# A change to a kernel

A Trainium2 kernel in raw Bass. Each change is traced through the code before it is run; then its result is given, and at the end why.

## The inputs

From the reference program:

~~~python
kernel_name = 'mk_flamingo_gated_d1_seqx_r8_08b214'
~~~

The reference program's inputs, by name, type and shape:

~~~text
x: float32 [1, 1024, 128]
ctx_1024: float32 [1, 6404, 128]
mask_Bx1xS2_ik0: int32 [1, 1, 6404]
g_xattn: float32 [1]
g_ffn: float32 [1]
L0_xattn_Wq: float32 [128, 128]
L0_xattn_bq: float32 [128]
L0_xattn_Wk: float32 [128, 128]
L0_xattn_bk: float32 [128]
L0_xattn_Wv: float32 [128, 128]
L0_xattn_bv: float32 [128]
L0_xattn_Wo: float32 [128, 128]
L0_xattn_bo: float32 [128]
L0_ffn_attn_norm_w: float32 [128]
L0_ffn_ffn_norm_w: float32 [128]
L0_ffn_qkv_w: float32 [128, 1536]
L0_ffn_qkv_b: float32 [1536]
L0_ffn_proj_w: float32 [1024, 128]
L0_ffn_proj_b: float32 [128]
L0_ffn_attn_sink: float32 [16]
L0_ffn_gate_w: float32 [128, 32]
L0_ffn_gate_b: float32 [32]
L0_ffn_W_up: float32 [32, 128, 256]
L0_ffn_W_down: float32 [32, 128, 128]
~~~

## The kernel

This version passes the check below. Parts that the changes do not touch are left out, as marked.

~~~python
from contextlib import ExitStack
import numpy as np
import concourse.bass as bass
from concourse import mybir
F32 = mybir.dt.float32
F32R = mybir.dt.float32r
BF16 = mybir.dt.bfloat16
I32 = mybir.dt.int32
U32 = mybir.dt.uint32
ALU = mybir.AluOpType
ACT = mybir.ActivationFunctionType
X = mybir.AxisListType.X
P = 128
S = 1024
D = 128
NT = S // P
SK = 6404
KC = 126
# ... lines 19 to 32 left out
NB = S // QB
QT = QB // P
NG = H // 4
HF = 16
KV = 4
DH = 64
# ... lines 39 to 63 left out
class Chain:
    def __init__(self, engine, sem):
        self.engine, self.sem, self.count = engine, sem, 0
    def __call__(self, instruction):
        self.count += 1
        instruction.then_inc(self.sem, 1)
        self.engine.wait_ge(self.sem, self.count)
def build(nc, a, out):
    with ExitStack() as root:
        sb_of, sem_of = {}, {}
        def sb(name, shape, dt=F32, ctx=root):
            return ctx.enter_context(nc.sbuf_tensor(name, shape, dt))
        def sem(name):
            return root.enter_context(nc.semaphore(name))
        ps = root.enter_context(nc.psum_tensor("ps", [P, 8, 512], F32))
        const = sb("const", [P, C_END])
        ident = const[:, C_ID:C_ID + P]
        x0 = sb("x0", [P, NT, D])
        x1 = sb("x1", [P, NT, D])
        stats = sb("stats", [P, NT, 6])
        mv = sb("mv", [P, NT, 2])
        st = sb("st", [P, 8, NT])
        gates = sb("gates", [P, 2])
        tanhs = sb("tanhs", [P, 2])
        k_dram = nc.dram_tensor("k_scratch", [NCE + 1, P, NP, KC], BF16).ap()
        v_dram = nc.dram_tensor("v_scratch", [NCE + 1, KC, H * (DK + 1)], F32).ap()
# ... lines 90 to 96 stand in the diff
        cs = sb("cs", [P, S])
        sinks = sb("sinks", [P, HF])
        wp = sb("wp", [P, HF * DH // P, D])
        bp = sb("bp", [P, D])
        norm2 = sb("norm2", [P, D])
        wg = sb("wg", [P, NE])
        bg = sb("bg", [P, NE])
        w_raw = sb("w_raw", [P, EB, 2 * FF + D])
        zeros = sb("zeros", [P, 512], BF16)
        in5, cs_in, sink_in, in7 = (sem(n) for n in ("in5", "cs_in", "sink_in", "in7"))
        expert_in = [sem(f"expert_in{n}") for n in range(EB)]
# ... lines 108 to 112 left out
        def moments(own, src, tiles):
            for t in tiles:
                last = nc.vector.bn_stats(stats[:, t, :], src[:, t, :])
            own(last)
            for t in tiles:
                last = nc.vector.bn_aggr(mv[:, t, :], stats[:, t, :])
            own(last)
        def layer_norm(own, root_is_ready, var_is_ready, src, dst):
            moments(own, src, range(NT))
            nc.vector.tensor_scalar(st[:, 2, :], mv[:, :, 1], EPS, None, ALU.add).then_inc(var_is_ready, 1)
            nc.vector.wait_ge(*root_is_ready)
            own(nc.vector.reciprocal(st[:, 4, :], st[:, 3, :]))
            for t in range(NT):
                last = nc.vector.tensor_scalar(dst[:, t, :], src[:, t, :], mv[:, t, 0:1], st[:, 4, t:t + 1],
                                               ALU.subtract, ALU.mult)
            own(last)
        def rms_scale(own, root_is_ready, src, dst, weight, done):
            nc.vector.wait_ge(*root_is_ready)
            own(nc.vector.reciprocal(st[:, 5, :], st[:, 3, :]))
            for t in range(NT):
                last = nc.vector.scalar_tensor_tensor(dst[:, t, :], src[:, t, :], st[:, 5, t:t + 1], weight[:, :],
                                                      ALU.mult, ALU.mult)
                if t % 4 == 3:
                    last.then_inc(done, 1)
        with ExitStack() as cross:
            q_all = sb("q_all", [P, 2, NP, S], BF16, cross)
# ... lines 139 to 151 left out
            qp = sb("qp", [P, 3, S], BF16, cross)
            qext = sb("qext", [EXT, S], BF16, cross)
            w_in, bk_in_ready, bk_ready, q_zero, q_written, q_loaded = (
                sem(n) for n in ("wkv_in", "bk_in_ready", "bk_ready", "q_zero", "q_written", "q_loaded"))
            chunk_in = [sem(f"chunk_in{n}") for n in range(2)]
            valid_in = [sem(f"valid_in{n}") for n in range(2)]
# ... lines 158 to 165 left out
            with ExitStack() as ph:
                xn = sb("xn", [P, NT, D], F32, ph)
                xT = sb("xT", [P, S], F32, ph)
                qf = sb("qf", [P, S], F32, ph)
                qr = sb("qr", [P, S], F32, ph)
# ... lines 171 to 176 left out
                consts_in, x_in, wq_in, mask_in, late_in = (sem(n) for n in
                                                             ("consts_in", "x_in", "wq_in", "mask_in", "late_in"))
                dve_own1, var_ready1, root_ready1, xn_ready, flag_ready, pos_ready = (
                    sem(n) for n in ("dve_own1", "var_ready1", "root_ready1", "xn_ready", "flag_ready", "pos_ready"))
                xt_in_psum, xt_ready, q_in_psum, q_parts_ready, tanh_ready, list_ready, q_ready = (
                    sem(n) for n in ("xt_in_psum", "xt_ready", "q_in_psum", "q_parts_ready", "tanh_ready",
                                     "list_ready", "q_ready"))
                q_high, q_mid, bk_step, ext_ready = (sem(n) for n in ("q_high", "q_mid", "bk_step", "ext_ready"))
# ... lines 185 to 188 left out
                def _(pool):
                    nc.gpsimd.memset(qext[:, :], 0.0)
                    nc.gpsimd.memset(bk[:, :, :].rearrange("p n r -> p (n r)").bitcast(F32), 0.0)
                    nc.gpsimd.memset(rows_m[:, :, :], 0.0).then_inc(ext_ready, 1)
                    pool.wait_ge(ext_ready, 1)
                    nc.gpsimd.memset(qext[0:3, :], 1.0).then_inc(ext_ready, 1)
                    for n, col in enumerate((C_BA, C_BB)):
                        pool.wait_ge(bk_step, 3 * n + 1)
                        nc.gpsimd.tensor_scalar(bk_sub[:, :, :], bk_high[:, :, :], const[0:5, col:col + 1], None,
                                                ALU.mult).then_inc(bk_step, 1)
                        pool.wait_ge(bk_step, 3 * n + 2)
                        nc.gpsimd.tensor_tensor((bk_in, bk)[n][0:5, :, :], bk_in[:, :, :], bk_sub[:, :, :], ALU.add
                                                ).then_inc((bk_step, bk_ready)[n], 1)
                    nc.gpsimd.memset(q_all[:, :, :, :].rearrange("p h n s -> p (h n s)").bitcast(F32), 0.0
                                     ).then_inc(q_zero, 1)
                @block.sync
                def _(sp):
# ... lines 206 to 223 left out
                    for half in range(2):
# ... lines 225 to 229 left out
                        sp.dma_start(q_dram[r:r + EXT, :, :],
                                     qext[:, :].unsqueeze(1).broadcast_to([EXT, NP, S])).then_inc(q_written, 16)
                @block.vector
                def _(dve):
# ... lines 234 to 248 left out
                    own(nc.vector.tensor_scalar(onehot[:, :], const[0:NC, C_IOTA:C_IOTA + NC],
                                                fl[:, 3:4], fl[:, 2:3], ALU.is_equal, ALU.mult))
# ... lines 251 to 255 left out
                    own(nc.vector.tensor_scalar(chunk_list[0:1, NCE + 1:NCE + 2], ps[0:1, 3, 0:1], -1.0, None,
                                                ALU.add))
# ... lines 258 to 262 left out
                    for n in range(2):
                        dve.wait_ge(q_in_psum, n + 1)
                        own(nc.vector.tensor_scalar(qf[:, 512 * n:512 * n + 512], ps[:, 6 + n, :], bq[:, 0:1],
                                                    float(DK) ** -0.5, ALU.add, ALU.mult))
                        nc.vector.engine_nop().then_inc(q_ready, 1)
                    for n in range(2):
                        r = slice(512 * n, 512 * n + 512)
                        dve.wait_ge(q_high, n + 1)
                        nc.vector.tensor_tensor(qr[:, r], qf[:, r], qp[:, 0, r], ALU.subtract).then_inc(q_ready, 1)
                    for n in range(2):
                        r = slice(512 * n, 512 * n + 512)
                        dve.wait_ge(q_mid, n + 1)
                        nc.vector.tensor_tensor(qp[:, 2, r], qr[:, r], qp[:, 1, r], ALU.subtract
                                                ).then_inc(q_parts_ready, 1)
                @block.scalar
                def _(act):
                    act.wait_ge(var_ready1, 1)
                    nc.scalar.activation(st[:, 3, :], st[:, 2, :], ACT.Sqrt).then_inc(root_ready1, 1)
                    act.wait_ge(bk_in_ready, 16)
                    act.wait_ge(consts_in, 16)
                    nc.scalar.copy(bk_high[:, :, :], bk_in[:, :, :]).then_inc(bk_step, 1)
                    act.wait_ge(bk_step, 3)
                    nc.scalar.copy(bk_high[:, :, :], bk_in[:, :, :]).then_inc(bk_step, 1)
                    for n in range(2):
                        act.wait_ge(q_ready, n + 1)
                        nc.scalar.copy(qp[:, 0, 512 * n:512 * n + 512], qf[:, 512 * n:512 * n + 512]
                                       ).then_inc(q_high, 1)
                    for n in range(2):
                        act.wait_ge(q_ready, n + 3)
                        nc.scalar.copy(qp[:, 1, 512 * n:512 * n + 512], qr[:, 512 * n:512 * n + 512]
                                       ).then_inc(q_mid, 1)
                    act.wait_ge(late_in, 64)
                    nc.scalar.activation(tanhs[:, :], gates[:, :], ACT.Tanh).then_inc(tanh_ready, 1)
                    act.wait_ge(tanh_ready, 1)
                @block.tensor
                def _(pe):
# ... lines 299 to 319 left out
            with ExitStack() as ph:
# ... lines 321 to 327 left out
                pool_passed = sem("pool_passed")
                sp_passed2, act_passed = sem("sp_passed2"), sem("act_passed")
                unmasked_ready, dve_own2 = sem("unmasked_ready"), sem("dve_own2")
                kv_written = [sem(f"kv_written{n}") for n in range(2)]
                masked, k_in_psum, v_in_psum, high_ready, rest_ready, mid_ready, k_ready, v_ready = (
                    sem(n) for n in ("masked", "k_in_psum", "v_in_psum", "high_ready", "rest_ready", "mid_ready",
# ... lines 334 to 340 left out
                def _(sp):
# ... lines 342 to 357 left out
                    for half in range(2):
                        r = slice(ROWS * half, ROWS * half + ROWS)
# ... lines 360 to 368 left out
                def _(pe):
                    n = pe.value_load(chunk_list[0:1, NCE:NCE + 1], min_val=1, max_val=NC)
                    pe.wait_ge(w_in, 48)
                    pe.wait_ge(bk_ready, 1)
                    def body(c, s):
                        pe.wait_ge(chunk_in[s], (c - s) * 16 + 32)
                        pe.wait_ge(v_ready, c + 1)
                        nc.tensor.matmul(ps[0:KC, 4 + s, 0:D], ctx_in[:, s, :], wv[:, :],
                                         start=True, stop=True).then_inc(v_in_psum, 1)
                        pe.wait_ge(masked, c + 1)
                        pe.wait_ge(rest_ready, c * 2 + 2)
                        for p in range(NP):
                            bank = ps[:, 2 * s + p // 4, KC * (p % 4):KC * (p % 4) + KC]
                            nc.tensor.matmul(bank, wk[:, p, :], ctx_m[:, s, :], start=True, stop=False)
                            last = nc.tensor.matmul(bank, bk[:, p, :], rows_m[:, s, :], start=False, stop=True)
                        last.then_inc(k_in_psum, 1)
                    each_chunk(pe, n, body)
                @block.scalar
                def _(act):
                    n = act.value_load(chunk_list[0:1, NCE:NCE + 1], min_val=1, max_val=NC)
                    def body(c, s):
                        act.wait_ge(k_in_psum, c + 1)
                        act.sem_inc(act_passed, 1)
                        act.wait_ge(rest_ready, c * 2 + 2)
                        nc.scalar.copy(flat(k_high, s), kbanks(s)).then_inc(high_ready, 1)
                        load_chunk(act, c + 2, s)
                        act.wait_ge(k_ready, c + 1)
                        for b in range(2):
                            act.wait_ge(rest_ready, c * 2 + (b + 5))
                            nc.scalar.copy(flat(k_mid, s)[:, b, :], flat(k_rest, s)[:, b, :]).then_inc(mid_ready, 1)
                    each_chunk(act, n, body)
                @block.gpsimd
                def _(pool):
                    n = pool.value_load(chunk_list[0:1, NCE:NCE + 1], min_val=1, max_val=NC)
                    pool.wait_ge(w_in, 48)
                    def body(c, s):
                        pool.wait_ge(chunk_in[s], (c - s) * 16 + 32)
                        pool.sem_inc(pool_passed, 1)
                        pool.wait_ge(rest_ready, c * 2 + 2)
                        pool.sem_inc(pool_passed, 1)
                        nc.gpsimd.tensor_scalar(unmasked[:, s, :], mask_b[:, s, :], 0.0, 0.0, ALU.is_equal,
                                                ALU.is_equal).then_inc(unmasked_ready, 1)
                        pool.wait_ge(unmasked_ready, c + 1)
                        nc.gpsimd.tensor_tensor(ctx_m[:, s, :], ctx_in[:, s, :], unmasked[:, s, :], ALU.mult)
                        nc.gpsimd.tensor_scalar(rows_m[0:5, s, :], unmasked[0:5, s, :], const[0:5, C_ROW4:C_ROW4 + 1],
                                                None, ALU.max).then_inc(masked, 1)
                    each_chunk(pool, n, body)
                @block.vector
                def _(dve):
# ... lines 418 to 422 left out
                    def body(c, s):
                        dve.wait_ge(high_ready, c + 1)
                        dve.wait_ge(k_ready, c + 2)
                        for b in range(2):
                            nc.vector.scalar_tensor_tensor(flat(k_rest, s)[:, b, :], flat(k_high, s)[:, b, :],
                                                           const[:, C_KA:C_KA + 1], kbanks(s)[:, b, :],
                                                           ALU.mult, ALU.add).then_inc(rest_ready, 1)
# ... lines 430 to 432 left out
                        nc.vector.scalar_tensor_tensor(vv[:, s, :, 0:DK],
# ... lines 434 to 436 left out
                                                       ALU.mult, ALU.add)
# ... lines 438 to 440 left out
                        for b in range(2):
                            dve.wait_ge(mid_ready, c * 2 + (b + 1))
                            last = nc.vector.scalar_tensor_tensor(flat(k_out, s)[:, b, :], flat(k_mid, s)[:, b, :],
                                                                  const[:, C_KB:C_KB + 1], flat(k_rest, s)[:, b, :],
                                                                  ALU.mult, ALU.add)
                        last.then_inc(k_ready, 1)
                    each_chunk(dve, n, body)
            with ExitStack() as ph:
# ... lines 449 to 460 left out
                dve_own3, zeros_ready, ends_in, sp_passed = (sem(n) for n in ("dve_own3", "zeros_ready", "ends_in",
                                                                             "sp_passed"))
                max_t, max_rows_ready, max_rows_in = sem("max_t"), sem("max_rows_ready"), sem("max_rows_in")
                oacc_saved = sem("oacc_saved")
# ... lines 465 to 477 left out
                def _(sp):
                    n = sp.value_load(chunk_list[0:1, NCE:NCE + 1], min_val=1, max_val=NC)
                    m = sp.value_load(chunk_list[0:1, NCE + 1:NCE + 2], min_val=0, max_val=NC - 1)
                    def load_k(dst, c, z):
                        sp.dma_start(dst, k_dram[bass.ds(c, 1)].rearrange("c r p k -> (c r) p k")).then_inc(z, 16)
                    def load_v(dst, c, z):
                        sp.dma_start(dst, v_dram[bass.ds(c, 1)].rearrange("c k n -> (c k) n")).then_inc(z, 16)
# ... lines 485 to 501 left out
                        if one:
                            sp.wait_ge(max_rows_ready, stage + 1)
                            for j in range(3):
                                for half in range(2):
                                    r = ROWS * half + ROW_MAX + j
                                    sp.dma_start(q_all[r:r + 1, half, :, QB * stage:QB * stage + QB],
                                                 neg_p[NP * half:NP * half + NP, j, :]).then_inc(max_rows_in, 16)
                    for s in range(EB):
                        load_expert(sp, s, s)
                    sp.wait_ge(max_rows_in, NB * 96)
                @block.gpsimd
# ... lines 513 to 519 stand in the diff
                    for dst, src in ((wp[:, :, :], a["proj_w"].rearrange("(f p) d -> p f d", p=P)),
                                     (bp[:, :], a["proj_b"].partition_broadcast(P)),
                                     (norm2[:, :], a["ffn_norm_w"].partition_broadcast(P)),
                                     (wg[:, :], a["gate_w"]), (bg[:, :], a["gate_b"].partition_broadcast(P))):
                        pool.dma_start(dst, src).then_inc(in7, 16)
                @block.tensor
                def _(pe):
                    n = pe.value_load(chunk_list[0:1, NCE:NCE + 1], min_val=1, max_val=NC)
                    m = pe.value_load(chunk_list[0:1, NCE + 1:NCE + 2], min_val=0, max_val=NC - 1)
                    pe.wait_ge(zeros_ready, 1)
                    pe.wait_ge(ends_in, 48)
# ... lines 531 to 611 left out
                def _(act):
# ... lines 613 to 616 left out
                    for stage in range(1, NB + 1):
# ... lines 618 to 634 left out
                        nc.scalar.copy(oacc[:, stage - 1, :, :].rearrange("p (b g) q -> p b (g q)", b=2),
                                       ps[:, AC:AC + 2, :]).then_inc(oacc_saved, 1)
                @block.vector
                def _(dve):
# ... lines 639 to 647 left out
                    for stage in range(NB):
# ... lines 649 to 667 left out
                        own(nc.vector.tensor_scalar(neg_f[:, :], ps[0:H, S1, 0:QB], -1.0, None, ALU.mult))
# ... lines 669 to 671 left out
                        own(nc.vector.tensor_tensor(neg_r[:, :], neg_f[:, :], neg_p[:, 0, :], ALU.subtract))
                        own(nc.vector.tensor_copy(neg_p[:, 1, :], neg_r[:, :]))
                        nc.vector.tensor_tensor(neg_p[:, 2, :], neg_r[:, :], neg_p[:, 1, :], ALU.subtract
# ... lines 675 to 677 left out
            with ExitStack() as ph:
                attn = sb("attn", [P, NT, D], F32, ph)
                attn_t = sb("attn_t", [P, S], F32, ph)
                recip = sb("recip", [P, 2, H], F32, ph)
                biased = sb("biased", [P, NT, D], F32, ph)
                heads_t, heads_free, attn_ready, at_in_psum, at_ready, y_in_psum, rec_ready = (
                    sem(n) for n in ("heads_t", "heads_free", "attn_ready", "at_in_psum", "at_ready",
                                     "y_in_psum", "rec_ready"))
                dve_own4 = sem("dve_own4")
                block = ph.enter_context(nc.Block())
                @block.tensor
                def _(pe):
# ... lines 690 to 710 left out
                def _(dve):
                    own = Chain(dve, dve_own4)
                    for t in range(NT):
# ... lines 714 to 717 left out
                        nc.vector.tensor_tensor(attn[:, t, :].rearrange("p (h d) -> p h d", d=DK), v[:, :, 0:DK],
                                                recip[:, t % 2, :].unsqueeze(2).broadcast_to([P, H, DK]),
                                                ALU.mult).then_inc(heads_free, 1)
# ... lines 721 to 723 left out
                    for n in range(2):
                        r = slice(4 * n, 4 * n + 4)
                        dve.wait_ge(y_in_psum, n + 1)
                        own(nc.vector.tensor_tensor(biased[:, r, :], ps[:, 4 + n, :].rearrange("p (t d) -> p t d", d=D),
                                                    bo[:, :].unsqueeze(1).broadcast_to([P, 4, D]), ALU.add))
                        own(nc.vector.scalar_tensor_tensor(
                            x1[:, r, :].rearrange("p t d -> p (t d)"), biased[:, r, :].rearrange("p t d -> p (t d)"),
                            tanhs[:, 0:1], x0[:, r, :].rearrange("p t d -> p (t d)"), ALU.mult, ALU.add))
        x2 = sb("x2", [P, NT, D])
        hT = sb("hT", [P, S])
        x3 = sb("x3", [P, NT, D])
        comb = sb("comb", [P, NT, NE])
        with ExitStack() as win:
            y_sb = sb("y_sb", [P, NT, HF * DH], F32, win)
            with ExitStack() as att:
                q_rot = sb("q_rot", [P, HF, S], F32, att)
                k_rot = sb("k_rot", [P, KV, S], F32, att)
# ... lines 741 to 759 stand in the diff
                                act.wait_ge(ks_psum, 2 * kv + n + 1)
                                nc.scalar.copy(k_rot[:, kv, 512 * n:512 * n + 512], ps[:, n, :]).then_inc(ks_free, 1)
                    @block.vector
# ... lines 763 to 775 stand in the diff
                                                    ps[:, 2 + m % 2, :].rearrange("p (t d) -> p t d", t=2),
                                                    bvv[:, :].unsqueeze(1).broadcast_to([P, 2, KV * DH]), ALU.add
# ... lines 778 to 787 stand in the diff
                    @block.tensor
                    def _(pe):
                        for t in range(NT):
                            pe.wait_ge(h_ready, t // 4 + 1)
# ... lines 792 to 798 stand in the diff
                                pe.wait_ge(v_free, m - 1)
                            for t in (2 * m, 2 * m + 1):
                                last = nc.tensor.matmul(ps[:, 2 + m % 2, 256 * (t % 2):256 * (t % 2) + 256],
                                                        hT[:, P * t:P * t + P], wvv[:, :], start=True, stop=True)
                            last.then_inc(v_psum, 1)
                        for m in range(HF + KV):
                            f = HF + m if m < KV else m - KV
                            for n in range(2):
# ... lines 807 to 822 stand in the diff
                    identb = sb("identb", [P, P], BF16, ph)
                    neg_sinks = sb("neg_sinks", [P, HF], F32, ph)
                    neg4 = sb("neg4", [P, 4], F32, ph)
                    neg_m = sb("neg_m", [P, NT, HF], F32, ph)
                    sums = sb("sums", [P, NT, HF], F32, ph)
                    sink_w = sb("sink_w", [P, 2, HF], F32, ph)
                    pw = sb("pw", [P, 2, 4, 2 * P], F32, ph)
                    pt = sb("pt", [P, 2, 4, 2, P], F32, ph)
                    band_ready, dve_own6, s_ready, m_ready, p_ready, t_ready, pt_ready, y_ready, y_free = (
                        sem(n) for n in ("band_ready", "dve_own6", "s_ready", "m_ready", "p_ready",
                                         "t_ready", "pt_ready", "y_ready", "y_free"))
                    red, sink_arg, sink_exp = sem("red"), sem("sink_arg"), sem("sink_exp")
                    block = ph.enter_context(nc.Block())
                    UNITS = NT * KV
                    @block.tensor
                    def _(pe):
                        pe.wait_ge(band_ready, 1)
                        for m in range(UNITS + 2):
                            if m < UNITS:
                                t, g = divmod(m, KV)
                                if m >= 2:
                                    pe.wait_ge(p_ready, m - 1)
                                for b in range(2):
                                    bank = ps[:, 2 * (m % 2) + b, :]
                                    nc.tensor.matmul(bank, identb[:, :],
                                                     band[:, min(t, 1), :, :, :].rearrange("p h k c -> p (h k c)"),
                                                     start=True, stop=False)
                                    for j in range(2):
                                        head = 4 * g + 2 * b + j
                                        c0 = 256 * j + (0 if t else P)
                                        last = nc.tensor.matmul(ps[:, 2 * (m % 2) + b, c0:256 * j + 256],
                                                                q_rot[:, head, P * t:P * t + P],
# ... lines 855 to 868 left out
                            if m >= 2:
                                k = m - 2
                                t, g = divmod(k, KV)
# ... lines 872 to 881 left out
                                if g == KV - 1:
                                    last.then_inc(y_ready, 1)
                    @block.scalar
                    def _(act):
                        for m in range(UNITS):
                            t, g = divmod(m, KV)
                            act.wait_ge(m_ready, m + 1)
                            if m >= 2:
                                act.wait_ge(t_ready, m - 1)
                            for j in range(4):
                                last = nc.scalar.activation(pw[:, m % 2, j, :],
                                                            ps[:, 2 * (m % 2) + j // 2, 256 * (j % 2):256 * (j % 2) + 256],
                                                            ACT.Exp, bias=neg_m[:, t, 4 * g + j:4 * g + j + 1],
                                                            accum_out=sums[:, t, 4 * g + j:4 * g + j + 1])
                            last.then_inc(p_ready, 1)
                            if g == KV - 1:
                                act.wait_ge(sink_arg, t + 1)
                                nc.scalar.activation(sink_w[:, t % 2, :], sink_w[:, t % 2, :], ACT.Exp
                                                     ).then_inc(sink_exp, 1)
                    @block.vector
                    def _(dve):
# ... lines 903 to 912 left out
                        own(nc.vector.tensor_scalar(neg_sinks[:, :], sinks[:, :], -1.0, None, ALU.mult))
                        for m in range(UNITS + 2):
                            if m < UNITS:
                                t, g = divmod(m, KV)
# ... lines 917 to 923 left out
                                if g == KV - 1:
                                    nc.vector.tensor_tensor(sink_w[:, t % 2, :], sinks[:, :], neg_m[:, t, :], ALU.add
# ... lines 926 to 931 left out
                            if m >= 2 and (m - 2) % KV == KV - 1:
                                t = (m - 2) // KV
                                dve.wait_ge(y_ready, t + 1)
                                dve.wait_ge(sink_exp, t + 1)
                                own(nc.vector.tensor_tensor(sums[:, t, :], sums[:, t, :], sink_w[:, t % 2, :], ALU.add))
                                own(nc.vector.reciprocal(sums[:, t, :], sums[:, t, :]))
                                nc.vector.tensor_tensor(y_sb[:, t, :].rearrange("p (h d) -> p h d", d=DH),
                                                        ps[:, 6:8, :].rearrange("p b (h d) -> p (b h) d", d=DH),
                                                        sums[:, t, :].unsqueeze(2).broadcast_to([P, HF, DH]), ALU.mult
                                                        ).then_inc(y_free, 1)
            h_high = sb("h_high", [P, S], F32R, win)
            h_low = sb("h_low", [P, S], F32R, win)
            w_high = sb("w_high", [P, EB, 2 * FF + D], F32R, win)
            w_low = sb("w_low", [P, EB, 2 * FF + D], F32R, win)
            c_rows = sb("c_rows", [P, EB, S], F32, win)
            c_t = sb("c_t", [NE, S], F32, win)
            w_high_ready, w_low_ready, c_written = (sem(n) for n in ("w_high_ready", "w_low_ready", "c_written"))
            c_in = [sem(f"c_in{n}") for n in range(EB)]
# ... lines 950 to 952 left out
            g_ready, u_ready, gated = (sem(n) for n in ("g_ready", "u_ready", "gated"))
            G0, U0, A0 = 0, 2, 4
            def three(bank, w, a_h, a_l, s, start, signal):
                nc.tensor.matmul(bank, w_high[:, s, w], a_h, start=start, stop=False, skip_group_check=True)
                nc.tensor.matmul(bank, w_low[:, s, w], a_h, start=False, stop=False, skip_group_check=True)
                nc.tensor.matmul(bank, w_high[:, s, w], a_l, start=False, stop=True, skip_group_check=True
                                 ).then_inc(signal, 1)
            def up(k):
                s, n = k // 2 % EB, k % 2
                r = slice(512 * n, 512 * n + 512)
                three(ps[:, G0 + n, :], slice(FF, 2 * FF), h_high[:, r], h_low[:, r], s, True, g_ready)
                three(ps[:, U0 + n, :], slice(0, FF), h_high[:, r], h_low[:, r], s, True, u_ready)
            with ExitStack() as ph:
# ... lines 966 to 974 left out
                dve_own7, var7, root7, h2_ready, yt_psum, yt_ready, pr_psum, h2t_psum, h2t_ready, gl_psum = (
                    sem(n) for n in ("dve_own7", "var7", "root7", "h2_ready", "yt_psum", "yt_ready", "pr_psum",
                                     "h2t_psum", "h2t_ready", "gl_psum"))
                ew_arg, ew_exp = sem("ew_arg"), sem("ew_exp")
                h_high_ready, h_low_ready, comb_ready, ct_psum, ct_ready = (
                    sem(n) for n in ("h_high_ready", "h_low_ready", "comb_ready", "ct_psum", "ct_ready"))
                block = ph.enter_context(nc.Block())
                @block.sync
                def _(sp):
                    sp.wait_ge(ct_ready, 2)
                    sp.dma_start(c_dram, c_t[:, :]).then_inc(c_written, 16)
                @block.gpsimd
                def _(pool):
                    for s in range(2):
                        pool.wait_ge(w_high_ready, s + 1)
                        nc.gpsimd.tensor_tensor(w_low[:, s, :], w_raw[:, s, :], w_high[:, s, :].bitcast(F32),
                                                ALU.subtract).then_inc(w_low_ready, 1)
                    for n in range(2):
                        pool.wait_ge(h_high_ready, n + 1)
                        nc.gpsimd.tensor_tensor(h_low[:, 512 * n:512 * n + 512], hT[:, 512 * n:512 * n + 512],
                                                h_high[:, 512 * n:512 * n + 512].bitcast(F32), ALU.subtract
                                                ).then_inc(h_low_ready, 1)
                    pool.wait_ge(h_low_ready, 2)
                    pool.wait_ge(w_low_ready, 2)
                @block.tensor
                def _(pe):
                    pe.wait_ge(in7, 80)
                    for t in range(NT + 1):
                        if t < NT:
                            for f in range(8):
                                b = 2 * (t % 2) + f // 4
                                last = nc.tensor.transpose(ps[:, b, P * (f % 4):P * (f % 4) + P],
                                                           y_sb[:, t, P * f:P * f + P], ident)
# ... lines 1008 to 1021 left out
                    for t in range(NT):
                        pe.wait_ge(h2t_ready, t // 4 + 1)
                        last = nc.tensor.matmul(ps[:, 6, NE * t:NE * t + NE], hT[:, P * t:P * t + P], wg[:, :],
# ... lines 1025 to 1037 left out
                def _(act):
                    for s in range(2):
                        act.wait_ge(expert_in[s], 32)
                        nc.scalar.copy(w_high[:, s, :], w_raw[:, s, :]).then_inc(w_high_ready, 1)
                    for t in range(NT):
                        for b in range(2):
                            act.wait_ge(yt_psum, 2 * t + b + 1)
                            if t >= 2:
                                act.wait_ge(pr_psum, t - 1)
                            nc.scalar.copy(y_t[:, t % 2, 4 * b:4 * b + 4, :].rearrange("p f c -> p (f c)"),
                                           ps[:, 2 * (t % 2) + b, :]).then_inc(yt_ready, 1)
                    act.wait_ge(var7, 1)
                    nc.scalar.activation(st[:, 3, :], st[:, 2, :], ACT.Sqrt).then_inc(root7, 1)
                    for n in range(2):
                        act.wait_ge(h2t_psum, n + 1)
                        nc.scalar.copy(hT[:, 512 * n:512 * n + 512], ps[:, n, :]).then_inc(h2t_ready, 1)
                        nc.scalar.copy(h_high[:, 512 * n:512 * n + 512], ps[:, n, :]).then_inc(h_high_ready, 1)
                    act.wait_ge(ew_arg, 1)
                    nc.scalar.activation(ew[:, :, :], ew[:, :, :], ACT.Exp).then_inc(ew_exp, 1)
                @block.vector
                def _(dve):
                    own = Chain(dve, dve_own7)
                    dve.wait_ge(in7, 80)
                    for n in range(2):
                        r = slice(4 * n, 4 * n + 4)
                        own(nc.vector.tensor_tensor(x3[:, r, :], x2[:, r, :],
                                                    bp[:, :].unsqueeze(1).broadcast_to([P, 4, D]), ALU.add))
                        dve.wait_ge(pr_psum, 4 * n + 4)
                        own(nc.vector.tensor_tensor(x3[:, r, :], ps[:, 4 + n, :].rearrange("p (t d) -> p t d", d=D),
                                                    x3[:, r, :], ALU.add))
# ... lines 1068 to 1070 left out
                    nc.vector.tensor_scalar(st[:, 2, :], st[:, 6, :], EPS, None, ALU.add).then_inc(var7, 1)
# ... lines 1072 to 1082 left out
                    nc.vector.tensor_tensor(ew[:, :, :], top[:, :, 0:TOPK], top[:, :, 0:1].broadcast_to([P, NT, TOPK]),
                                            ALU.subtract).then_inc(ew_arg, 1)
# ... lines 1085 to 1090 left out
                    for j in range(TOPK):
                        dst = comb if j == 0 else eq
# ... lines 1093 to 1102 left out
            with ExitStack() as ph:
# ... lines 1104 to 1109 left out
                scaled_ready, d_done, low_ready8 = (sem(n) for n in ("scaled_ready", "d_done", "low_ready8"))
                silu_ready, high_ready8 = sem("silu_ready"), sem("high_ready8")
                acc_ready, acc_back, dve_own8, o_ready, o_out, sp_passed8, pool_passed8 = (
                    sem(n) for n in ("acc_ready", "acc_back", "dve_own8", "o_ready", "o_out", "sp_passed8",
# ... lines 1114 to 1123 left out
                def _(sp):
                    sp.wait_ge(c_written, 16)
                    for s in range(EB):
                        load_c(sp, s, s)
                    def body(e, last):
                        if not last:
                            for s in range(EB):
                                sp.wait_ge(w_low_ready, e + (s + 1))
                                sp.sem_inc(sp_passed8, 1)
                                load_expert(sp, e + EB + s, s)
                                sp.wait_ge(scaled_ready, 2 * e + (2 * s + 4))
                                sp.sem_inc(sp_passed8, 1)
                                load_c(sp, e + EB + s, s)
                    turns(sp, body)
                    sp.wait_ge(o_ready, 1)
                    sp.dma_start(out.rearrange("b (t p) d -> p (b t) d", p=P), x1[:, :, :]).then_inc(o_out, 16)
                    sp.wait_ge(o_out, 16)
                @block.tensor
                def _(pe):
# ... lines 1143 to 1165 left out
                def _(act):
                    def gate(e, k):
                        act.wait_ge(g_ready, 2 * e + (k + 1))
                        act.wait_ge(scaled_ready, 2 * e + (k + 1))
                        nc.scalar.activation(silu[:, k % 2, :], ps[:, G0 + k % 2, :], ACT.Silu).then_inc(silu_ready, 1)
                    gate(0, 0)
                    def body(e, last):
                        for k in range(UE):
                            if not (last and k == UE - 1):
                                gate(e, k + 1)
                            act.wait_ge(gated, 2 * e + (k + 3))
                            act.wait_ge(d_done, 2 * e + (k + 1))
                            nc.scalar.copy(a_high[:, k % 2, :], act_f[:, k % 2, :]).then_inc(high_ready8, 1)
                            if k % 2 == 0 and k // 2 < slots(last):
                                s = (k // 2 + 2) % EB
                                act.wait_ge(expert_in[s], 32 // EB * (e + (k // 2 + 2 - s)) + 32)
                                nc.scalar.copy(w_high[:, s, :], w_raw[:, s, :]).then_inc(w_high_ready, 1)
                    turns(act, body)
                    act.wait_ge(d_done, 2 * NE + 2)
                    nc.scalar.copy(acc_t[:, 0:512], ps[:, A0, :]).then_inc(acc_ready, 1)
                @block.gpsimd
                def _(pool):
                    def body(e, last):
                        for k in range(UE):
                            s, n = k // 2, k % 2
                            if n == 0:
                                pool.wait_ge(c_in[s], 16 // EB * e + 16)
                                pool.sem_inc(pool_passed8, 1)
                            pool.wait_ge(silu_ready, 2 * e + (k + 1))
                            pool.wait_ge(gated, 2 * e + (k + 1))
                            nc.gpsimd.tensor_tensor(scaled[:, n, :], silu[:, n, :], c_rows[:, s, 512 * n:512 * n + 512],
                                                    ALU.mult).then_inc(scaled_ready, 1)
                    turns(pool, body)
                @block.vector
                def _(dve):
# ... lines 1201 to 1209 left out
                    def body(e, last):
                        for k in range(UE):
# ... lines 1212 to 1216 left out
                            if k % 2 == 0 and k // 2 < slots(last):
                                s = (k // 2 + 2) % EB
                                dve.wait_ge(w_high_ready, e + (k // 2 + 3))
                                nc.vector.tensor_tensor(w_low[:, s, :], w_raw[:, s, :], w_high[:, s, :].bitcast(F32),
                                                        ALU.subtract).then_inc(w_low_ready, 1)
# ... lines 1222 to 1236 left out
    for _ in range(3):
# ... lines 1238 to 1320 left out
~~~

## The check

Each version is built for the chip and then run in the instruction-level simulator with its race detector on. The run must end, and the outputs must be finite and agree with the reference within bounds. A version can fail by a data race, a semaphore race, a deadlock, NaN or inf, wrong values, a read of memory that it has not written, or a refusal by the build. The simulator fills memory that was never written with NaN and refuses most reads of bytes that still belong to an earlier tile. The race detector takes semaphore waits and drains, with what follows from them, as order. Queue order serves between TensorE's matmuls and transposes, except in the row-tile case below; on another engine it does not order a compute instruction's write after an earlier compute instruction's read, whatever the distance. It also counts as data races, when nothing orders them, two engines on one PSUM bank and 32-partition quadrant, reads included; two matmuls from different row tiles of one tiling mode into one bank and quadrant; and two Pool instructions in which different Q7 cores both read or both write the same 16 partitions, the cores being counted from each operand's start partition. A wait on an engine's compute instruction covers its earlier compute instructions. Most reads of SBUF or PSUM bytes last written under another tensor's name are refused, padding included.

## Change 1, to the kernel above

~~~diff
--- before.py
+++ after.py
@@ -90,7 +90,6 @@
         c_dram = nc.dram_tensor("expert_weight_scratch", [NE, S], F32).ap()
         q_dram = nc.dram_tensor("q_scratch", [P, NP, S], BF16).ap()
         norm_w = sb("norm_w", [P, D])
-        wqk = sb("wqk", [P, HF + KV, P])
         bqk = sb("bqk", [P, HF + KV])
         wvv = sb("wvv", [P, KV * DH])
         bvv = sb("bvv", [P, KV * DH])
@@ -513,7 +512,7 @@
                 def _(pool):
                     pool.wait_ge(ends_in, 48)
                     pool.dma_start(norm_w[:, :], a["attn_norm_w"].partition_broadcast(P)).then_inc(in5, 16)
-                    for dst, src in ((wqk[:, :, :], a["wqk"]), (bqk[:, :], a["bqk"]), (wvv[:, :], a["wvv"]),
+                    for dst, src in ((bqk[:, :], a["bqk"]), (wvv[:, :], a["wvv"]),
                                      (bvv[:, :], a["bvv"].partition_broadcast(P)), (cs[:, :], a["cs"])):
                         pool.dma_start(dst, src).then_inc(cs_in, 16)
                     pool.dma_start(sinks[:, :], a["sink"].partition_broadcast(P)).then_inc(sink_in, 16)
@@ -741,19 +740,44 @@
                 v_tok = sb("v_tok", [P, NT, KV * DH], F32, att)
                 with ExitStack() as ph:
                     h = sb("h", [P, NT, D], F32, ph)
-                    k_cs = sb("k_cs", [P, KV, S], F32, ph)
+                    k_cs = sb("k_cs", [P, 2, S], F32, ph)
+                    wqk = y_sb[:, :, :].rearrange("p t n -> p (t n)")[:, 0:(HF + KV) * P].rearrange(
+                        "p (f n) -> p f n", n=P)
+                    wqk_low = sb("wqk_low", [P, HF + KV, P], F32R, ph)
+                    wqk_high = sb("wqk_high", [P, HF + KV, P], F32R, ph)
+                    ht_high = sb("ht_high", [P, S], F32R, ph)
+                    ht_low = sb("ht_low", [P, S], F32R, ph)
+                    WB = 5
+                    wqk_in, wqk_high_ready, wqk_ready, ht_high_ready, ht_low_ready = (
+                        sem(n) for n in ("wqk_in", "wqk_high_ready", "wqk_ready", "ht_high_ready", "ht_low_ready"))
                     dve_own5, var5, root5, h_ready, ht_psum, ht_ready = (
                         sem(n) for n in ("dve_own5", "var5", "root5", "h_ready", "ht_psum", "ht_ready"))
                     v_psum, v_free, qk_psum, qk_free, ks_psum, ks_free = (
                         sem(n) for n in ("v_psum", "v_free", "qk_psum", "qk_free", "ks_psum", "ks_free"))
                     block = ph.enter_context(nc.Block())
+                    @block.sync
+                    def _(sp):
+                        sp.dma_start(wqk, a["wqk"]).then_inc(wqk_in, 16)
+                    @block.gpsimd
+                    def _(pool):
+                        for b in range((HF + KV) // WB):
+                            f = slice(WB * b, WB * b + WB)
+                            pool.wait_ge(wqk_high_ready, b + 1)
+                            nc.gpsimd.tensor_tensor(wqk_low[:, f, :], wqk[:, f, :], wqk_high[:, f, :].bitcast(F32),
+                                                    ALU.subtract).then_inc(wqk_ready, 1)
+                        pool.wait_ge(wqk_ready, (HF + KV) // WB)
                     @block.scalar
                     def _(act):
+                        act.wait_ge(wqk_in, 16)
+                        for b in range((HF + KV) // WB):
+                            f = slice(WB * b, WB * b + WB)
+                            nc.scalar.copy(wqk_high[:, f, :], wqk[:, f, :]).then_inc(wqk_high_ready, 1)
                         for n in range(2):
                             act.wait_ge(var5, n + 1)
                             nc.scalar.activation(st[:, 3, :], st[:, 2, :], ACT.Sqrt).then_inc(root5, 1)
                         for n in range(2):
                             act.wait_ge(ht_psum, n + 1)
+                            nc.scalar.copy(ht_high[:, 512 * n:512 * n + 512], ps[:, n, :]).then_inc(ht_high_ready, 1)
                             nc.scalar.copy(hT[:, 512 * n:512 * n + 512], ps[:, n, :]).then_inc(ht_ready, 1)
                         for kv in range(KV):
                             for n in range(2):
@@ -763,13 +787,18 @@
                     def _(dve):
                         own = Chain(dve, dve_own5)
                         layer_norm(own, (root5, 1), var5, x1, x2)
-                        moments(own, x2, range(NT))
-                        own(nc.vector.tensor_tensor(st[:, 6, :], mv[:, :, 0], mv[:, :, 0], ALU.mult))
-                        own(nc.vector.tensor_tensor(st[:, 6, :], st[:, 6, :], mv[:, :, 1], ALU.add))
+                        own(nc.vector.tensor_tensor(st[:, 6, :], st[:, 4, :], st[:, 4, :], ALU.mult))
+                        own(nc.vector.tensor_tensor(st[:, 6, :], st[:, 6, :], mv[:, :, 1], ALU.mult))
                         nc.vector.tensor_scalar(st[:, 2, :], st[:, 6, :], EPS, None, ALU.add).then_inc(var5, 1)
                         dve.wait_ge(in5, 16)
                         rms_scale(own, (root5, 2), x2, h, norm_w, h_ready)
-                        dve.wait_ge(cs_in, 80)
+                        for n in range(2):
+                            r = slice(512 * n, 512 * n + 512)
+                            dve.wait_ge(ht_high_ready, n + 1)
+                            dve.wait_ge(ht_ready, n + 1)
+                            nc.vector.tensor_tensor(ht_low[:, r], hT[:, r], ht_high[:, r].bitcast(F32),
+                                                    ALU.subtract).then_inc(ht_low_ready, 1)
+                        dve.wait_ge(cs_in, 64)
                         for m in range(NT // 2):
                             dve.wait_ge(v_psum, m + 1)
                             nc.vector.tensor_tensor(v_tok[:, 2 * m:2 * m + 2, :],
@@ -778,10 +807,12 @@
                                                     ).then_inc(v_free, 1)
                         for m in range(HF + KV):
                             f = HF + m if m < KV else m - KV
-                            dst = k_cs[:, m, :] if m < KV else q_rot[:, f, :]
+                            dst = k_cs[:, m % 2, :] if m < KV else q_rot[:, f, :]
                             for n in range(2):
                                 u = 2 * m + n
                                 dve.wait_ge(qk_psum, u + 1)
+                                if 2 <= m < KV:
+                                    dve.wait_ge(ks_psum, 2 * (m - 2) + n + 1)
                                 nc.vector.scalar_tensor_tensor(dst[:, 512 * n:512 * n + 512], ps[:, 4 + u % 4, :],
                                                                bqk[:, f:f + 1], cs[:, 512 * n:512 * n + 512],
                                                                ALU.add, ALU.mult).then_inc(qk_free, 1)
@@ -792,7 +823,7 @@
                             last = nc.tensor.transpose(ps[:, t // 4, P * (t % 4):P * (t % 4) + P], h[:, t, :], ident)
                             if t % 4 == 3:
                                 last.then_inc(ht_psum, 1)
-                        pe.wait_ge(cs_in, 80)
+                        pe.wait_ge(cs_in, 64)
                         pe.wait_ge(ht_ready, 2)
                         for m in range(NT // 2):
                             if m >= 2:
@@ -807,16 +838,23 @@
                                 u = 2 * m + n
                                 if u >= 4:
                                     pe.wait_ge(qk_free, u - 3)
-                                nc.tensor.matmul(ps[:, 4 + u % 4, :], wqk[:, f, :], hT[:, 512 * n:512 * n + 512],
-                                                 start=True, stop=True).then_inc(qk_psum, 1)
-                            if 2 <= m < 2 + KV:
+                                r = slice(512 * n, 512 * n + 512)
+                                pe.wait_ge(ht_low_ready, 2)
+                                pe.wait_ge(wqk_ready, f // WB + 1)
+                                bank = ps[:, 4 + u % 4, :]
+                                nc.tensor.matmul(bank, wqk_high[:, f, :], ht_high[:, r], start=True, stop=False)
+                                nc.tensor.matmul(bank, wqk_low[:, f, :], ht_high[:, r], start=False, stop=False)
+                                nc.tensor.matmul(bank, wqk_high[:, f, :], ht_low[:, r], start=False, stop=True
+                                                 ).then_inc(qk_psum, 1)
+                            if 1 <= m < 1 + KV:
                                 for n in range(2):
-                                    u = 2 * (m - 2) + n
+                                    u = 2 * (m - 1) + n
                                     pe.wait_ge(qk_free, u + 1)
                                     if u >= 2:
                                         pe.wait_ge(ks_free, u - 1)
                                     nc.tensor.matmul(ps[:, n, :], const[:, C_SUM:C_SUM + P],
-                                                     k_cs[:, m - 2, 512 * n:512 * n + 512], start=True, stop=True
+                                                     k_cs[:, (m - 1) % 2, 512 * n:512 * n + 512],
+                                                     start=True, stop=True
                                                      ).then_inc(ks_psum, 1)
                 with ExitStack() as ph:
                     band = sb("band", [P, 2, 2, 2, P], BF16, ph)
~~~

### Trace

1. Hunks in order.
- Hunk 1 removes the root tensor `wqk`.
- Hunk 2 drops its DMA from the Pool list; `cs_in` now gets four DMAs.
- Hunk 3 shrinks `k_cs` to 2 slots and makes `wqk` a view of `y_sb`. It adds F32R `wqk_low`, `wqk_high`, `ht_high`, `ht_low`, five semaphores, an SP load, a Pool subtract loop, and ACT copies to `wqk_high` and `ht_high` (banks 0, 1).
- Hunk 4 replaces the second `moments` by a formula, adds the DVE `ht_low` subtract and sets `cs_in` to 64.
- Hunk 5 uses `k_cs[:, m % 2]` with a wait on `ks_psum`.
- Hunk 6 sets PE's `cs_in` to 64.
- Hunk 7 issues three F32R matmuls per bank 4..7 and moves the C_SUM matmul one m earlier.

2. `cs_in`: `bqk`, `wvv`, `bvv`, `cs` give 4 × 16 = 64. Both waits are at the full count, so all four have landed.

3. Space per partition, added: `wqk_low` and `wqk_high` 20 × 128 × 4 = 10240 B each, `ht_high` and `ht_low` 4096 B each, 28672 B in all. Removed: root `wqk` 10240 B and half of `k_cs`, 8192 B. Net growth is 10240 B in this phase, and other phases shrink by 10240 B. Already live here are `q_rot` 64 KiB, `k_rot` 16, `y_sb` 32, `v_tok` 8. `C_END`, `EB`, `FF` and `NE` are left out, so the total cannot be formed. Parking `wqk` in `y_sb` suggests space is tight.

4. The view `wqk`: `y_sb` rows hold 8 × 1024 = 8192 elements and the view takes 2560, in bounds. SP writes it under the name `y_sb`. ACT reads after `act.wait_ge(wqk_in, 16)`. Pool reads after `wqk_high_ready >= b + 1`, which follows from that wait. The next phase overwrites `y_sb`; Pool ends on `pool.wait_ge(wqk_ready, 4)`, which covers Pool's reads and, through `wqk_high_ready`, ACT's.

5. Weight split, b = 0..3, f slices 0:5, 5:10, 10:15, 15:20. PE waits `wqk_ready >= f // 5 + 1`. At m = 0, f = 16 gives 4; m = 3, f = 19 gives 4; m = 4, f = 0 gives 1; m = 19, f = 15 gives 4. The maximum is 4, so each is reachable, and only Pool increments it. The Pool instructions carry no wait on each other, but all three operands start at partition 0, so each Q7 core reads and writes only its own 16 partitions in every instruction. ACT's four copies come before the Sqrt and depend only on the DMA, so no cycle forms.

6. Operands. ACT writes F32R from F32 SBUF and from PSUM; Pool and DVE write F32R in SBUF, reading the high part through `.bitcast(F32)`. Pool touches no PSUM. The F32R matmul has 128 columns of weights and 512 moving columns, one bank. Mixing plain and F32R matmuls on PE involves different banks. Whether the builder wants `skip_group_check` for a start/middle/stop group is not printed. Each group here is three contiguous matmuls into one whole bank, `start=True` first and `stop=True` last.

7. Banks 0 and 1 on ACT. Both copies follow `act.wait_ge(ht_psum, n + 1)`; PE's later transposes go to bank 1 while bank 0 is read. The `ht_high` copy precedes the `hT` copy, so `pe.wait_ge(ht_ready, 2)` covers all four before the C_SUM matmul overwrites `ps[:, n]`. The two copies write different tensors.

8. `ht_low`: DVE waits both `ht_high_ready` and `ht_ready` at n + 1. PE waits `ht_low_ready >= 2` before the qk matmuls, which orders `ht_high` and `ht_low`. Is there a cycle? The DVE step needs ACT, which needs PE's transposes, which need `h_ready` from `rms_scale`, earlier on DVE. The v matmuls need `v_free` from DVE after the subtract, and the subtract needs nothing from them. The chain is one-way.

9. The removed `moments` took two `own` waits with it. Which hazards did they close? `layer_norm` ends with `own(last)`, so `x2` is complete and the reads of `st[:, 4]` and `mv` are finished. The new reads `st[:, 4, :]` and `mv[:, :, 1]` were written under earlier `own` calls. The write of `st[:, 2]` after ACT's first Sqrt read is closed by `wait_ge(root5, 1)`. ACT's second write of `st[:, 3]` follows `var5 >= 2`, after the completed reciprocal that read it.

10. Values. `x2 = (x1 - mean) * rstd` with no affine term in the printed `layer_norm`, so the mean square of `x2` is var × rstd², which is `st4 * st4 * mv[:, :, 1]`. `mv` still holds the moments of `x1`. The old and new values differ only by rounding; both carry the Sqrt error through `st4`. The split product is high·high + low·high + high·low, dropping only low·low, a second-order term. The bounds are not printed.

11. `k_cs` ring. DVE writes slot m % 2, half n, at u = 2m + n. PE at m reads slot (m − 1) % 2 after `qk_free >= 2(m − 1) + n + 1`, exactly the count of the DVE write for kv = m − 1, half n. At m = 1 that is 1, 2 for slot 0; at m = 4 it is 7, 8 for slot 1 (kv 3). Overwrite: DVE m = 2 waits `ks_psum >= n + 1`, the reads of kv 0; m = 3 waits 3, 4, the reads of kv 1. The halves match. From m = 4 on the target is `q_rot`.

12. Deadlock in the ring? PE order: qk u0, u1; u2, u3; sums for kv 0 (need `qk_free` 1, 2); u4, u5 (need 1, 2); sums for kv 1 (need `qk_free` 3, 4 and `ks_free` 1, 2); u6, u7; sums for kv 2 (need `qk_free` 5, 6). DVE u4, u5 need `ks_psum` 1, 2, issued before PE's u4. DVE u6, u7 need 3, 4, issued before PE's u6. ACT's loop waits `ks_psum >= 2 * kv + n + 1` in the same order 1..8. Bank reuse stays closed by `ks_free >= u - 1` and `qk_free >= u - 3`. Every wait points backwards.

13. Semaphore races: each new semaphore has one incrementing engine and in-order counts; `wqk_in` has one DMA waited at 16.

14. Weighing. No ordering fault appears in the printed lines. The riskiest new access is DVE's overwrite of `k_cs[:, m % 2]`, closed by `dve.wait_ge(ks_psum, 2 * (m - 2) + n + 1)`. What stays open is the space total of step 3 and the number of available semaphores after five more, either of which would show as a build refusal; a value miss is less likely. The forecast is a pass.

Verdict before the run: it passes the check (chance of passing: 77 in 100).

### Result

The version passed the check.

## Why change 1 passed

A near version failed with a data race:

~~~text
PsumBankConflict: PSUM bank conflict (core 0): DVE READ(ps) and the earlier Activation READ(ps) both use PSUM bank 0, partitions 0-31, and nothing orders them: the earlier instruction is Activation instruction #390 and engine DVE is only synchronized with Activation instructions through #389.
Prior Instruction I-6624 : ACT TensorCopy out=[dt.float32@hT_set:[[1024, 128], [1, 512]]] in=[dt.float32@ps_set:[[4096, 128], [1, 512]]]  update:S[ht_ready]++1
[cut]
~~~

From that version to this one:

~~~diff
--- before.py
+++ after.py
@@ -796,5 +796,6 @@
                             r = slice(512 * n, 512 * n + 512)
                             dve.wait_ge(ht_high_ready, n + 1)
-                            nc.vector.tensor_tensor(ht_low[:, r], ps[:, n, :], ht_high[:, r].bitcast(F32),
+                            dve.wait_ge(ht_ready, n + 1)
+                            nc.vector.tensor_tensor(ht_low[:, r], hT[:, r], ht_high[:, r].bitcast(F32),
                                                     ALU.subtract).then_inc(ht_low_ready, 1)
                         dve.wait_ge(cs_in, 64)
~~~

The tight place is the `ht_low` subtract on DVE, next to ACT's two copies out of `ps[:, n, :]`. ACT copies to `ht_high` first and to `hT` second. In the near version DVE read `ps[:, n, :]` after only `dve.wait_ge(ht_high_ready, n + 1)`, which covers the first copy and not the second. The message names that pair: a DVE read of bank 0, partitions 0-31, against ACT's copy I-6624 into `hT_set`, Activation instruction #390, with DVE synchronized only through #389, likely the `ht_high` copy.

The deciding rule is in the message and in the Trainium skill, "PSUM — Partial Sum Buffer": two engines on one bank and quadrant at once collide, reads against reads included, and colliding readers mostly get wrong data. The two agree.

The passing version reads `hT[:, r]` from SBUF, so this subtract leaves banks 0 and 1 to ACT, and `dve.wait_ge(ht_ready, n + 1)` orders that read after the copy that writes `hT`. Either edit without the other was not run.

The three-matmul product omits low·low, a precision choice rather than a fit. The pass is a simulator result and settles nothing about the chip.

The trace in hindsight. The forecast was right. Steps 7 and 8 decided it: both ACT copies precede `ht_ready`, and DVE waits `ht_high_ready` and `ht_ready` at n + 1. Step 8 never asked whether DVE and ACT share a bank, the risk the near version shows; step 14 ranked the `k_cs` overwrite as riskiest instead.

Step 3 left the space total open on left-out constants, and step 6 left the group check open; the check as a whole accepted both, and the five new semaphores. Step 10 lacked the bounds; the values fell within them.

To carry over. When a change adds a second consumer of a PSUM result, list every engine that touches that bank and check that the wait covers the other engine's last access to it, reads included, not only the copy whose output is needed.
